# A change to a kernel

A Trainium2 kernel in raw Bass. Each change is traced through the code before it is run; then its result is given, and at the end why.

## The inputs

The reference program's inputs, by name, type and shape:

~~~text
x: float32 [4, 256, 256]
ctx_1024: float32 [4, 256, 128]
L0_xattn_in_proj_w: float32 [256, 128]
L0_xattn_conv_w: float32 [256, 1, 4]
L0_xattn_conv_b: float32 [256]
L0_xattn_x_proj_w: float32 [40, 256]
L0_xattn_dt_proj_w: float32 [256, 8]
L0_xattn_dt_proj_b: float32 [256]
L0_xattn_A_log: float32 [256, 16]
L0_xattn_D: float32 [256]
L0_ffn_w_gate: float32 [1024, 256]
L0_ffn_w_up: float32 [1024, 256]
L0_ffn_w_down: float32 [256, 1024]
L1_xattn_Wq: float32 [128, 128]
L1_xattn_bq: float32 [128]
L1_xattn_Wk: float32 [128, 128]
L1_xattn_bk: float32 [128]
L1_ffn_w_fc: float32 [1024, 256]
L1_ffn_w_proj: float32 [256, 1024]
~~~

## The kernel

This version passes the check below. Parts that the changes do not touch are left out, as marked.

~~~python
from contextlib import ExitStack
import numpy as np
import concourse.bass as bass
from concourse import mybir
F32 = mybir.dt.float32
BF16 = mybir.dt.bfloat16
ALU = mybir.AluOpType
ACT = mybir.ActivationFunctionType
AX = mybir.AxisListType
P = 128
B, L, D = 4, 256, 256
T = L // P
C = 128
NST = 16
# ... lines 15 to 17 left out
NQ = 4
QUADS = NST // NQ
STEPS = QUADS * T
SPOTS = 3 * STEPS
ROUND = 12582912.0
QB = 128.0
# ... lines 24 to 29 stand in the diff
        def sb(name, shape, dt=F32):
            return ctx.enter_context(nc.sbuf_tensor(name, shape, dt))
        def ps(name):
            return ctx.enter_context(nc.psum_tensor(name, [P, 512], F32))
        def sem(name):
            return ctx.enter_context(nc.semaphore(name))
        X = sb("X", [P, B, T, D])
        CT = sb("CT", [P, B, TAPS - 1 + L])
# ... lines 38 to 43 left out
        ALOG = sb("ALOG", [P, T, NST])
        AEXP = sb("AEXP", [P, T, NST])
        ANEG = sb("ANEG", [P, T, NST])
# ... lines 47 to 78 left out
        ZN = sb("ZN", [P, T, L])
# ... lines 80 to 91 left out
        X1 = X2 = X3 = XR
# ... lines 93 to 97 left out
        XN = sb("XN", [P, T, D])
        XQ = sb("XQ", [P, T, D])
        XN2, D3, C3 = XN, XN, XQ
# ... lines 101 to 111 left out
        XM = sb("XM", [P, T, G8, P])
        HA = sb("HA", [P, T, G8, P])
        HB = sb("HB", [P, T, G8, P])
# ... lines 115 to 135 left out
        S1 = sb("S1", [P, T])
        X3T = X2T
        HG = XM[:, :, :, :].rearrange("p t c l -> p t (c l)")
        ST3 = sb("ST3", [P, T, 2, 6])
# ... lines 140 to 145 stand in the diff
        NG2 = sb("NG2", [P, T])
        GI2 = sb("GI2", [P, T])
        GN2 = sb("GN2", [P, T])
        S2 = sb("S2", [P, T])
        NG = sb("NG", [P, T])
        HC = HB[:, :, :, :].rearrange("p t c l -> p t (c l)")
# ... lines 152 to 158 left out
        d_ctx = [sem(f"d_ctx{b}") for b in range(B)]
        d_x = [sem(f"d_x{b}") for b in range(B)]
        d_in, d_cw, d_xp, d_dtw, d_vec, d_alog = (sem(n) for n in (
            "d_in", "d_cw", "d_xp", "d_dtw", "d_vec", "d_alog"))
        d_qk, d_eye, d_had, d_sel = (sem(n) for n in ("d_qk", "d_eye", "d_had", "d_sel"))
        d_w = [sem(f"d_w{i}") for i in range(5)]
        d_out = [sem(f"d_out{b}") for b in range(B)]
        s_const = sem("s_const")
        s_wconv = sem("s_wconv")
        s_aneg = sem("s_aneg")
        s_aexp = sem("s_aexp")
# ... lines 170 to 193 left out
        s_zn = sem("s_zn")
# ... lines 195 to 238 left out
        s_xn2 = sem("s_xn2")
# ... lines 240 to 245 left out
        s_c3 = sem("s_c3")
        s_x3T = sem("s_x3T")
        s_x3Ts = sem("s_x3Ts")
        s_fc = sem("s_fc")
        s_h = sem("s_h")
        s_st3 = sem("s_st3")
        s_rs3 = sem("s_rs3")
        s_mr3 = sem("s_mr3")
        s_hd = sem("s_hd")
        s_gm2 = sem("s_gm2")
        s_hc = sem("s_hc")
        s_hT = sem("s_hT")
# ... lines 258 to 262 left out
        def _(sync):
            for b in range(B):
                sync.dma_start(CT[:, b, TAPS - 1:], ctxT[:, b, :]).then_inc(d_ctx[b], 16)
                if b == 0:
# ... lines 267 to 273 left out
                    sync.dma_start(ALOG[:, :, :], alog).then_inc(d_alog, 16)
                    sync.dma_start(SELC[:, :], sel).then_inc(d_sel, 16)
                sync.dma_start(X[:, b, :, :], x[:, b, :, :]).then_inc(d_x[b], 16)
# ... lines 277 to 287 left out
            for b in range(B):
# ... lines 289 to 291 left out
            for b in range(B):
                sync.wait_ge(d_out[b], 16 * T)
        @block.tensor
        def _(pe):
            def prep_conv(b):
# ... lines 297 to 309 left out
            def prep_xdbl(b):
                pe.wait_ge(s_u, b + 1)
                pe.wait_ge(d_xp, 16)
                for c in range(T):
                    mm = pe.matmul(PA[0:104, 0:L], XPW[:, c, :], U2[:, b % 2, c, :],
                                   start=(c == 0), stop=(c == T - 1))
                mm.then_inc(s_xdbl, 1)
            def prep_dt(b):
                pe.wait_ge(s_xd, b + 1)
                pe.wait_ge(d_dtw, 16)
                for c in range(T):
                    mm = pe.matmul(PA[:, c * L:(c + 1) * L], DTW[96:104, c * P:(c + 1) * P],
                                   XD[96:104, :], start=True, stop=True)
                mm.then_inc(s_dtp, 1)
            def bcast_b(b, q):
# ... lines 325 to 334 left out
            def bcast_c(b, q):
# ... lines 336 to 342 left out
            def attn_qk(b):
                pe.wait_ge(d_qk, 64)
                nb = min(b + 2, B)
                pe.wait_ge(s_relu, 2 * nb)
# ... lines 347 to 353 left out
            def attn_energy(b):
                pe.wait_ge(s_qk, 2 * (b + 1))
                for t in range(T):
                    mm = pe.matmul(PA[:, t * L:(t + 1) * L], QK[:, 0, t * P:(t + 1) * P], QK[:, 1, :],
                                   start=True, stop=True)
                mm.then_inc(s_en, 1)
            def attn_turn(b):
                pe.wait_ge(s_pn, 2 * (b + 1))
                for c in range(T):
                    for t in range(T):
                        mm = pe.transpose(PA[:, c * L + t * P:c * L + (t + 1) * P],
                                          PN[:, t, c * P:(c + 1) * P], EYE[:, :])
                mm.then_inc(s_pT, 1)
            def weight_sums(first, n):
                pe.wait_ge(s_wabs, first + n)
                pe.wait_ge(s_const, 4)
                if first:
                    pe.wait_ge(s_wsc, 5)
                pe.matmul(R[0][:, 0:n], ONES[:, :], WSUM[:, first:first + n],
                          start=True, stop=True).then_inc(s_wtot, 1)
            def turn_y(b):
# ... lines 375 to 382 left out
            def turn_q1(b):
# ... lines 384 to 390 left out
            def gate_up(b, j):
# ... lines 392 to 407 left out
            def turn_x(b, j):
# ... lines 409 to 418 left out
            def hadamard(b, j):
# ... lines 420 to 436 left out
            def turn_q2(b, t):
                pe.wait_ge(s_q2, 2 * b + t + 1)
                pe.wait_ge(s_yq, 4 * b + 2 * t + (2 if t == 0 else 1))
                r = R[t][:, :].bitcast(BF16)
                for c in range(G8):
                    mm = pe.transpose(r[:, c * P:(c + 1) * P], Q2[:, t, c * P:(c + 1) * P], EYEB[:, :])
                mm.then_inc(s_q2T, 1)
            def down(b, t):
# ... lines 445 to 453 left out
            def turn_x2(b):
                pe.wait_ge(s_xn2, 2 * (b + 1))
                pe.wait_ge(s_q2Ts, 2 * (b + 1))
                for c in range(T):
                    for t in range(T):
                        j = (c * T + t) * P
                        mm = pe.transpose(R[0][:, j:j + P], XN2[:, t, c * P:(c + 1) * P], EYE[:, :])
                mm.then_inc(s_x2T, 1)
            def attend(b):
# ... lines 463 to 469 left out
            def turn_x3(b):
                pe.wait_ge(s_c3, b + 1)
                for c in range(T):
                    for t in range(T):
                        j = (c * T + t) * P
                        mm = pe.transpose(R[2][:, j:j + P], C3[:, t, c * P:(c + 1) * P], EYE[:, :])
                mm.then_inc(s_x3T, 1)
            def fc(b, j):
# ... lines 478 to 489 left out
            def turn_h(b, j):
                t, i = j // 2, j % 2
                pe.wait_ge(s_hc, 2 * b + t + 1)
# ... lines 493 to 496 left out
                for c in range(4):
                    mm = pe.transpose(R[(1, 2, 0, 1)[j]][:, c * P:(c + 1) * P],
                                      HC[:, t, (4 * i + c) * P:(4 * i + c + 1) * P], EYE[:, :])
                mm.then_inc(s_hT, 1)
            def project(b, t):
                pe.wait_ge(s_hTs, 4 * b + 2 * t + 2)
                for c in range(G8):
# ... lines 504 to 586 stand in the diff
                act.wait_ge(s_conv, b + 1)
                act.wait_ge(d_vec, 48)
                act.wait_ge(s_wconv, 3)
# ... lines 590 to 596 left out
            def prep_xd(b):
                act.wait_ge(s_xdbl, b + 1)
                if b > 0:
                    act.wait_ge(s_dtp, b)
                    act.wait_ge(s_parts, 4 * b)
                act.activation(XD[:, :], PA[0:104, 0:L], ACT.Copy, scale=0.5).then_inc(s_xd, 1)
            def prep_exp(b):
# ... lines 604 to 610 left out
                act.activation(EB[:, :, :], EB[:, :, :], ACT.Exp, scale=-1.0).then_inc(s_e, 1)
            def prep_ln(b):
                act.wait_ge(s_w1e, 2 * b + 1)
                if b > 0:
                    act.wait_ge(s_dt, 2 * b)
                act.activation(LNB[:, :, :], WB[:, :, :], ACT.Ln).then_inc(s_ln, 1)
            def prep_z(b):
                act.wait_ge(s_zn, 2 * (b + 1))
                if b > 0:
                    act.wait_ge(s_sz, b)
                act.activation(ZTH[:, :, :], ZN[:, :, :], ACT.Tanh, scale=0.5).then_inc(s_zth, 1)
            def decay(b, s):
                g = STEPS * b + s
                q, c = s // T, s % T
                if s == 0:
                    act.wait_ge(s_dt, 2 * b + 1)
                    if b == 0:
                        act.wait_ge(s_aneg, 1)
# ... lines 629 to 631 left out
                for n in range(NQ):
                    i = act.activation(DA[:, g % NDA, n, 1:L], DT[:, b % 2, c, 1:L], ACT.Exp,
                                       scale=ANEG[:, c, NQ * q + n:NQ * q + n + 1])
                i.then_inc(s_da, 1)
            def attn_qk(b):
                act.wait_ge(s_pqk, b + 1)
                if b > 0:
                    act.wait_ge(s_en, b)
                for i in range(2):
                    act.activation(QK[:, i, :], PA[:, i * L:(i + 1) * L], ACT.Identity,
                                   bias=BQK[:, i:i + 1]).then_inc(s_qk, 1)
            def attn_exp(b):
# ... lines 644 to 649 left out
            def attn_copy(b):
                act.wait_ge(s_pT, b + 1)
                if b > 1:
                    act.wait_ge(s_pxm, b - 1)
                act.activation(AT[:, b % 2, :, :], PA[:, :].rearrange("p (c l) -> p c l", c=T),
                               ACT.Copy).then_inc(s_AT, 1)
# ... lines 656 to 659 left out
            def weight_abs(i):
                act.wait_ge(d_w[i], 16)
                if i:
                    act.wait_ge(s_wabs, i)
                act.activation(WABS, weight_src(i), ACT.Abs,
                               accum_out=WSUM[:, i:i + 1]).then_inc(s_wabs, 1)
            def weight_round(i):
                act.wait_ge(s_wsc, 5 if i < 3 else 10)
                act.activation(weight_src(i), weight_src(i), ACT.Identity, bias=ROUNDC[:, 0:1],
                               scale=WREC[:, i:i + 1]).then_inc(s_wrnd, 1)
            def copy_q1(b):
                act.wait_ge(s_qT, b + 1)
                if b > 0:
                    act.wait_ge(s_gu, 4 * b)
                act.activation(QT[:, :, :, :].rearrange("p a b c -> p (a b c)"),
                               R[1][:, 0:256].bitcast(BF16), ACT.Copy).then_inc(s_qTs, 1)
            def gate_tanh(b, j):
# ... lines 677 to 682 left out
            def copy_x(b, j):
# ... lines 684 to 689 left out
            def quant_y(b, j):
# ... lines 691 to 696 left out
            def copy_q2(b, t):
                act.wait_ge(s_q2T, 2 * b + t + 1)
                if b > 0:
                    act.wait_ge(s_dn, 2 * b)
                act.activation(Q2T[:, t, :, :].rearrange("p c l -> p (c l)"), R[t][:, :].bitcast(BF16),
                               ACT.Copy).then_inc(s_q2Ts, 1)
            def copy_x2(b):
                act.wait_ge(s_x2T, b + 1)
                if b > 0:
                    act.wait_ge(s_pxm, b)
                act.activation(X2T[:, :, :, :].rearrange("p a b c -> p (a b c)"), R[0][:, :],
                               ACT.Copy).then_inc(s_x2Ts, 1)
            def copy_x3(b):
                act.wait_ge(s_x3T, b + 1)
                if b > 0:
                    act.wait_ge(s_fc, 4 * b)
                act.activation(X3T[:, :, :, :].rearrange("p a b c -> p (a b c)"), R[2][:, :],
                               ACT.Copy).then_inc(s_x3Ts, 1)
            def gelu(b, j):
                t, i = j // 2, j % 2
                act.wait_ge(s_fc, 4 * b + j + 1)
                if b > 0:
                    act.wait_ge(s_hd, 2 * b)
                act.activation(HG[:, t, i * 512:(i + 1) * 512], R[j % 3][:, :], ACT.Gelu,
                               scale=S1[:, t:t + 1]).then_inc(s_h, 1)
            def copy_h(b, j):
                t, i = j // 2, j % 2
                act.wait_ge(s_hT, 4 * b + j + 1)
                if b > 0:
                    act.wait_ge(s_pj, 2 * b)
# ... lines 727 to 810 stand in the diff
                for t in range(T):
                    dve.bn_stats(STT[:, i, t, :], src[:, t, :]).then_inc(s_lnst[i], 1)
                for t in range(T):
                    dve.wait_ge(s_lnst[i], 5 * b + t + 1)
                    dve.bn_aggr(MV[:, i, t, :], STT[:, i, t, :]).then_inc(s_lnst[i], 1)
                dve.wait_ge(s_lnst[i], 5 * b + 4)
                dve.tensor_scalar(VE[:, i, :], MV[:, i, :, 1], scale, add, ALU.mult, ALU.add)\
                    .then_inc(s_lnst[i], 1)
            def norm_rows(i, b, src, dst, done):
                dve.wait_ge(s_rstd[i], b + 1)
                for t in range(T):
                    dve.tensor_scalar(dst[:, t, :], src[:, t, :], MV[:, i, t, 0:1], RS[:, i, t:t + 1],
                                      ALU.subtract, ALU.mult).then_inc(done, 1)
            def prep_u(b):
                dve.wait_ge(s_act, 4 * (b + 1))
                if b > 1:
                    dve.wait_ge(s_v, 3 * (b - 1))
                dve.scalar_tensor_tensor(out=U2[:, b % 2, :, :], in0=TH[:, :, :], scalar=1.0,
                                         in1=CACC[:, :, :], op0=ALU.add, op1=ALU.mult).then_inc(s_u, 1)
            def prep_split(b):
                pt = PARTS[:, b % 2, :]
                dve.wait_ge(s_xd, b + 1)
                if b > 1:
                    dve.wait_ge(s_cb, QUADS * (b - 1))
                dve.tensor_copy(pt, XD[0:96, :]).then_inc(s_parts, 1)
                dve.wait_ge(s_parts, 4 * b + 1)
                dve.tensor_tensor(R1, XD[0:96, :], pt, ALU.subtract).then_inc(s_parts, 1)
# ... lines 838 to 841 left out
                dve.tensor_tensor(pt[64:96, :], R1[64:96, :], pt[64:96, :], ALU.subtract).then_inc(s_parts, 1)
            def prep_softplus1(b):
                dve.wait_ge(s_ax, 2 * (b + 1))
                for c in range(T):
                    dve.tensor_scalar(RELU[:, c, :], PA[:, c * L:(c + 1) * L], VEC[:, 1, c:c + 1], 0.0,
                                      ALU.add, ALU.max).then_inc(s_relu, 1)
                dve.wait_ge(s_e, b + 1)
                dve.tensor_scalar(WB[:, :, :], EB[:, :, :], 1.0, None, ALU.add).then_inc(s_w1e, 1)
                dve.wait_ge(s_w1e, 2 * b + 1)
                dve.scalar_tensor_tensor(out=RES[:, :, :], in0=WB[:, :, :], scalar=-1.0, in1=EB[:, :, :],
                                         op0=ALU.add, op1=ALU.subtract).then_inc(s_w1e, 1)
                dve.wait_ge(s_w1e, 2 * b + 2)
                dve.wait_ge(s_relu, 2 * b + 2)
                dve.tensor_tensor(RELU[:, :, :], RELU[:, :, :], RES[:, :, :], ALU.subtract).then_inc(s_res, 1)
            def prep_softplus2(b):
                dve.wait_ge(s_ln, b + 1)
                dve.wait_ge(s_res, b + 1)
                if b > 1:
                    dve.wait_ge(s_da, STEPS * (b - 1))
                dve.tensor_tensor(DT[:, b % 2, :, :], LNB[:, :, :], RELU[:, :, :], ALU.add).then_inc(s_dt, 1)
                dve.wait_ge(s_dt, 2 * b + 1)
                dve.scalar_tensor_tensor(out=DTU[:, b % 2, :, :], in0=DT[:, b % 2, :, :], scalar=0.5,
                                         in1=U2[:, b % 2, :, :], op0=ALU.mult, op1=ALU.mult).then_inc(s_dt, 1)
            def prep_sz(b):
                dve.wait_ge(s_zth, b + 1)
                dve.scalar_tensor_tensor(out=SZ[:, b % 2, :, :], in0=ZTH[:, :, :], scalar=1.0,
                                         in1=ZN[:, :, :], op0=ALU.add, op1=ALU.mult).then_inc(s_sz, 1)
            def drive(b, s):
                g, q, c = STEPS * b + s, s // T, s % T
                dve.wait_ge(s_dt, 2 * (b + 1))
                dve.wait_ge(s_bb, QUADS * b + q + 1)
                if g >= NH:
                    dve.wait_ge(s_z, g - NH + 1)
                dve.tensor_tensor(H[:, g % NH, :, :], BB[:, :, :],
                                  DTU[:, b % 2, c, :].unsqueeze(1).to_broadcast([P, NQ, L]),
                                  ALU.mult).then_inc(s_dbu, 1)
            def scan(b, s):
# ... lines 879 to 882 left out
                dve.tensor_tensor_scan(hh, DA[:, g % NDA, :, :].rearrange("p n l -> p (n l)"), hh, 0.0,
                                       ALU.mult, ALU.add).then_inc(s_scan, 1)
            def read_out(b, s):
                g, q = STEPS * b + s, s // T
                dve.wait_ge(s_scan, g + 1)
                dve.wait_ge(s_cb, QUADS * b + q + 1)
# ... lines 889 to 893 left out
            def attn_max(b):
                dve.wait_ge(s_en, b + 1)
                if b > 0:
                    dve.wait_ge(s_ex, 2 * b)
                dve.tensor_reduce(NMX[:, :], PA[:, :].rearrange("p (t l) -> p t l", t=T), AX.X, ALU.max,
                                  negate=True).then_inc(s_mx, 1)
            def attn_norm(b):
# ... lines 901 to 908 left out
            def weight_scales(first, n):
# ... lines 910 to 929 left out
            def weight_ternary(i):
# ... lines 931 to 937 left out
            def gate_y(b):
# ... lines 939 to 941 left out
                for c in range(T):
                    dve.scalar_tensor_tensor(out=YS[:, c, :], in0=U2[:, b % 2, c, :], scalar=HALF[:, 1, c:c + 1],
                                             in1=YS[:, c, :], op0=ALU.mult, op1=ALU.add).then_inc(s_v, 1)
                dve.wait_ge(s_v, 3 * b + 2)
                dve.wait_ge(s_sz, b + 1)
                dve.tensor_tensor(V2[:, :, :], YS[:, :, :], SZ[:, b % 2, :, :], ALU.mult).then_inc(s_v, 1)
            def rows_x1(b):
# ... lines 949 to 954 left out
            def quant1(b):
# ... lines 956 to 963 left out
                dve.tensor_scalar(AMC[:, :], AM[:, :], EPS0, None, ALU.max).then_inc(s_am, 1)
                dve.wait_ge(s_am, a + 2)
                dve.reciprocal(RC[:, :], AMC[:, :]).then_inc(s_am, 1)
                dve.tensor_scalar(GAH[:, :], AMC[:, :], WSC[:, 0:1], None, ALU.mult).then_inc(s_am, 1)
                dve.tensor_scalar(KA[:, :], AMC[:, :], WSC[:, 1:2], None, ALU.mult).then_inc(s_am, 1)
                dve.wait_ge(s_am, a + 5)
                dve.tensor_scalar(QS[:, :], RC[:, :], QB, None, ALU.mult).then_inc(s_am, 1)
                dve.tensor_tensor(KK[:, :], KA[:, :], AMC[:, :], ALU.mult).then_inc(s_am, 1)
# ... lines 972 to 980 left out
            def gated(b, j):
# ... lines 982 to 984 left out
                dve.scalar_tensor_tensor(out=SG[:, j % 2, :], in0=TG[:, j % 2, :], scalar=1.0,
                                         in1=R[(2 * j + 2) % 3][:, :], op0=ALU.add, op1=ALU.mult)\
# ... lines 987 to 990 left out
                dve.tensor_tensor(XM[:, t, 4 * i:4 * i + 4, :], SG[:, j % 2, :].rearrange("p (c l) -> p c l", c=4),
                                  R[(2 * j + 3) % 3][:, :].rearrange("p (c l) -> p c l", c=4), ALU.mult)\
                    .then_inc(s_xm, 1)
            def stage_b(b, t):
# ... lines 995 to 999 left out
                dve.tensor_tensor(o[:, :, 0, :], a[:, :, 0, :], a[:, :, 1, :], ALU.add).then_inc(s_hB, 1)
                dve.tensor_tensor(o[:, :, 1, :], a[:, :, 0, :], a[:, :, 1, :], ALU.subtract).then_inc(s_hB, 1)
            def scales2(b, t):
                n = 10 * b + 5 * t
                for i in range(2):
                    j = 2 * t + i
                    dve.wait_ge(s_Y, 4 * b + j + 1)
                    dve.tensor_reduce(AM2[:, t, i:i + 1], R[(2, 0, 1, 2)[j]][:, :], AX.X, ALU.max,
# ... lines 1008 to 1013 left out
                dve.tensor_scalar(AMT[:, t:t + 1], AMX[:, t:t + 1], KK[:, t:t + 1], EPS0, ALU.mult, ALU.max)\
# ... lines 1015 to 1017 left out
                dve.tensor_scalar(DSC[:, t:t + 1], AMT[:, t:t + 1], WSC[:, 2:3], None, ALU.mult)\
                    .then_inc(s_qs2, 1)
                dve.wait_ge(s_qs2, n + 4)
                dve.tensor_scalar(QS2[:, t:t + 1], RC2[:, t:t + 1], KK[:, t:t + 1], QB, ALU.mult, ALU.mult)\
                    .then_inc(s_qs2, 1)
            def quant2(b, t):
                dve.wait_ge(s_yq, 4 * b + 2 * t + 2)
                if b > 0:
                    dve.wait_ge(s_q2T, 2 * b)
                dve.tensor_scalar(Q2[:, t, :], YQ[:, t, :], ROUND, QB - 1, ALU.subtract, ALU.min)\
                    .then_inc(s_q2, 1)
            def rows_x2(b):
                for t in range(T):
                    dve.wait_ge(s_dn, 2 * b + t + 1)
                    dve.scalar_tensor_tensor(out=X2[:, t, :], in0=R[2 if t == 0 else 0][:, 0:D],
                                             scalar=DSC[:, t:t + 1], in1=X1[:, t, :], op0=ALU.mult,
# ... lines 1034 to 1039 stand in the diff
                                  ALU.add).then_inc(s_x3, 1)
                dve.wait_ge(s_x3, b + 1)
                norm_stats(3, b, X3, 1.0 + EPS1, EPS0 * EPS1)
            def scales3(b):
                norm_rows(3, b, X3, D3, s_d3)
# ... lines 1045 to 1049 left out
                dve.tensor_reduce(GM[:, :], D3[:, :, :], AX.X, ALU.max, apply_absolute_value=True)\
# ... lines 1051 to 1053 left out
                dve.tensor_scalar(NG[:, :], GM[:, :], -1.0, None, ALU.mult).then_inc(s_gm, 1)
                dve.wait_ge(s_gm, a + 3)
                dve.tensor_tensor(GN[:, :], GM[:, :], GI[:, :], ALU.mult).then_inc(s_gm, 1)
                dve.wait_ge(s_gm, a + 4)
                dve.tensor_scalar(S1[:, :], GN[:, :], WMEAN[:, 3:4], None, ALU.mult).then_inc(s_gm, 1)
                for t in range(T):
                    i = dve.tensor_scalar(C3[:, t, :], D3[:, t, :], GM[:, t:t + 1], NG[:, t:t + 1],
                                          ALU.min, ALU.max)
                i.then_inc(s_c3, 1)
            def hidden_stats(b, j):
                t, i = j // 2, j % 2
                dve.wait_ge(s_h, 4 * b + j + 1)
                dve.bn_stats(ST3[:, t, i, :], HG[:, t, i * 512:(i + 1) * 512]).then_inc(s_st3, 1)
            def hidden_norm(b, t):
# ... lines 1068 to 1073 stand in the diff
                dve.wait_ge(s_hd, 2 * b + t + 1)
                dve.tensor_reduce(GM2[:, t:t + 1], HD[:, t, :], AX.X, ALU.max, apply_absolute_value=True)\
                    .then_inc(s_gm2, 1)
                dve.wait_ge(s_gm2, n + 1)
                dve.tensor_scalar(NG2[:, t:t + 1], GM2[:, t:t + 1], -1.0, None, ALU.mult).then_inc(s_gm2, 1)
                dve.reciprocal(GI2[:, t:t + 1], GM2[:, t:t + 1]).then_inc(s_gm2, 1)
                dve.wait_ge(s_gm2, n + 3)
                dve.tensor_tensor(GN2[:, t:t + 1], GM2[:, t:t + 1], GI2[:, t:t + 1], ALU.mult).then_inc(s_gm2, 1)
# ... lines 1082 to 1087 stand in the diff
                if b > 1:
                    dve.wait_ge(d_out[b - 2], 16 * T)
                dve.scalar_tensor_tensor(out=XO[:, b % 2, t, :], in0=R[2 if t == 0 else 0][:, 0:D],
                                         scalar=S2[:, t:t + 1], in1=X3[:, t, :], op0=ALU.mult,
                                         op1=ALU.add).then_inc(s_o, 1)
# ... lines 1093 to 1096 left out
            dve.wait_ge(d_in, 16)
            dve.wait_ge(d_cw, 16)
            dve.tensor_tensor(WCONV[:, :, :], CW, INW[:, :].unsqueeze(1).to_broadcast([P, TAPS, D]),
                              ALU.mult).then_inc(s_wconv, 1)
# ... lines 1101 to 1196 stand in the diff
                g, q, c = STEPS * b + s, s // T, s % T
                pool.wait_ge(s_z, g + 1)
                if q == 1:
                    if b > 0:
                        pool.wait_ge(s_fold, 4 * (b - 1) + 2 * c + 1)
                    pool.tensor_tensor(ACC[:, c, :, :], Z[:, (g - T) % NZ, :, :], Z[:, g % NZ, :, :],
                                       ALU.add).then_inc(s_acc, 1)
                else:
                    pool.wait_ge(s_acc, 6 * b + s - 3)
                    pool.tensor_tensor(ACC[:, c, :, :], ACC[:, c, :, :], Z[:, g % NZ, :, :],
                                       ALU.add).then_inc(s_acc, 1)
            def fold(b, c):
                pool.wait_ge(s_acc, 6 * b + 5 + c)
                pool.tensor_tensor(FOLD[:, c, :, :], ACC[:, c, 0:2, :], ACC[:, c, 2:4, :], ALU.add)\
# ... lines 1211 to 1214 left out
                pool.tensor_tensor(YS[:, c, :], FOLD[:, c, 0, :], FOLD[:, c, 1, :], ALU.add).then_inc(s_fold, 1)
            def stage_a(b, t):
                pool.wait_ge(s_xm, 4 * b + 2 * t + 2)
                if b > 0:
                    pool.wait_ge(s_hB, 4 * b)
                for i, op in enumerate((ALU.add, ALU.subtract)):
                    pool.tensor_tensor(HA[:, t, 4 * i:4 * i + 4, :], XM[:, t, 0:4, :], XM[:, t, 4:8, :], op)\
                        .then_inc(s_hA, 1)
            def hidden_rows(b, t):
# ... lines 1224 to 1272 stand in the diff
    import concourse.bacc as bacc
    from concourse.bass_utils import run_bass_kernel_spmd
    a = {k: np.asarray(v) for k, v in inputs.items()}
    def rows(v):
        return v.reshape(B, T, P, -1).transpose(2, 0, 1, 3)
# ... lines 1278 to 1313 left out
    feed, args = {}, []
    for name in _NAMES:
        v = np.ascontiguousarray(arrays[name])
        feed[f"in_{name}"] = v
        args.append(nc.dram_tensor(f"in_{name}", v.shape, mybir.dt.from_np(v.dtype), kind="ExternalInput").ap())
    args.append(nc.dram_tensor("out_0", (P, B, T, D), F32, kind="ExternalOutput").ap())
# ... lines 1320 to 1323 left out
~~~

## The check

Each version is built for the chip and then run in the instruction-level simulator with its race detector on. The run must end, and the outputs must be finite and agree with the reference within bounds. A version can fail by a data race, a semaphore race, a deadlock, NaN or inf, wrong values, a read of memory that it has not written, or a refusal by the build. The simulator fills memory that was never written with NaN and refuses most reads of bytes that still belong to an earlier tile.

## Change 1, to the kernel above

~~~diff
--- before.py
+++ after.py
@@ -24,6 +24,30 @@
 EPS0 = 1e-5
 EPS1 = 1e-6
 G8 = FF // P
+SP = {
+    "conv": -20, "xdbl": -18, "dt": -16,
+    "bb": [0, 2, 8, 14], "cb": [0, 5, 11, 17],
+    "qk": 13, "energy": 15, "turn_p": 20,
+    "turn_y": 28, "turn_q1": 30, "gate_up": [30, 32, 33, 34],
+    "turn_x": [36, 36, 38, 38], "hadamard": [36, 38, 38, 39], "turn_q2": [41, 42], "down": [41, 42],
+    "turn_x2": 44, "attend": 44, "turn_x3": 46, "fc": [46, 47, 48, 49],
+    "turn_h": [50, 50, 51, 51], "project": [50, 51],
+    "wsum": [13, 19],
+    "act": -20, "xd": -18, "exp": -16, "ln": -14, "zt": -7,
+    "decay": [-1, -1, 0, 3, 6, 9, 12, 15],
+    "aqk": 13, "aexp": 17, "acopy": 21,
+    "copy_q1": 30, "tanh": [30, 32, 33, 34], "copy_x": [36, 36, 38, 38], "quant_y": [39, 39, 40, 40],
+    "copy_q2": [41, 42], "copy_x2": 44, "copy_x3": 46, "gelu": [47, 47, 48, 49], "copy_h": [50, 50, 51, 51],
+    "wabs": [8, 9, 10, 15, 16], "wround": [17, 18, 19, 21, 22],
+    "u": -18, "split": -16, "sp1": -15, "sp2": -13, "zs": -13, "zr": -8, "sz": -5,
+    "amax": 16, "anorm": 19,
+    "gate_y": 28, "x1": 29, "quant1": 30, "gated": [32, 33, 34, 35], "stage_b": [36, 38],
+    "scales2": [39, 40], "quant2": [41, 42], "x2": 43, "x2r": 44, "x3": 45, "scales3": 46,
+    "hstats": [48, 48, 49, 49], "hnorm": [48, 49], "hrange": [49, 50], "hclip": [49, 50], "out": [51, 51],
+    "wscale": [14, 20], "wter": [18, 19, 20, 22, 23],
+    "sum": [None, None, 10, 11, 16, 17, 22, 23], "fold": [25, 25],
+    "root": [-13, 29, 43, 45], "stage_a": [34, 36], "hrows": [48, 49],
+}
 def build(nc, x, ctxT, inproj, convw, convb, xprojT, dtprojT, dtb, alog, dskip, wgate, wup, wdown,
           wq, wk, bq, bk, wfc, wproj, eye, had, sel, out):
     with ExitStack() as ctx:
@@ -140,6 +164,7 @@
         MV3 = sb("MV3", [P, T, 2])
         VE3 = sb("VE3", [P, T])
         RS3 = sb("RS3", [P, T])
+        NM3 = sb("NM3", [P, T])
         MR3 = sb("MR3", [P, T])
         HD = HA[:, :, :, :].rearrange("p t c l -> p t (c l)")
         GM2 = sb("GM2", [P, T])
@@ -504,83 +529,31 @@
                     mm = pe.matmul(R[2 if t == 0 else 0][:, 0:D], HT[:, t, c, :], WPR[:, c, :],
                                    start=(c == 0), stop=(c == G8 - 1))
                 mm.then_inc(s_pj, 1)
-            prep_conv(0)
-            prep_xdbl(0)
-            prep_dt(0)
+            plan = [(bcast_b, SP["bb"][q], q) for q in range(QUADS)]
+            plan += [(bcast_c, SP["cb"][q], q) for q in range(QUADS)]
+            plan += [(prep_conv, SP["conv"]), (prep_xdbl, SP["xdbl"]), (prep_dt, SP["dt"]),
+                     (attn_qk, SP["qk"]), (attn_energy, SP["energy"]), (attn_turn, SP["turn_p"])]
+            plan += [(turn_h, SP["turn_h"][j], j) for j in range(4)]
+            plan += [(project, SP["project"][t], t) for t in range(T)]
+            plan += [(turn_y, SP["turn_y"]), (turn_q1, SP["turn_q1"])]
+            plan += [(gate_up, SP["gate_up"][j], j) for j in range(4)]
+            plan += [(turn_x, SP["turn_x"][j], j) for j in range(4)]
+            plan += [(hadamard, SP["hadamard"][j], j) for j in range(4)]
+            for t in range(T):
+                plan += [(turn_q2, SP["turn_q2"][t], t), (down, SP["down"][t], t)]
+            plan += [(turn_x2, SP["turn_x2"]), (attend, SP["attend"]), (turn_x3, SP["turn_x3"])]
+            plan += [(fc, SP["fc"][j], j) for j in range(4)]
             pe.wait_ge(d_eye, 16)
             pe.wait_ge(s_eyeb, 1)
-            for it in range(B + 2):
-                b, nb, pb, tb = it, it + 1, it - 1, it - 2
-                for k in range(SPOTS):
-                    if b < B and k == 0:
-                        bcast_b(b, 0)
-                        bcast_c(b, 0)
-                    if b < B and k % 6 == 2 and k // 6 + 1 < QUADS:
-                        bcast_b(b, k // 6 + 1)
-                    if b < B and k % 6 == 5 and k // 6 + 1 < QUADS:
-                        bcast_c(b, k // 6 + 1)
-                    if nb < B:
-                        if k == 4:
-                            prep_conv(nb)
-                        if k == 6:
-                            prep_xdbl(nb)
-                        if k == 8:
-                            prep_dt(nb)
-                    if b < B:
-                        if k == 13:
-                            attn_qk(b)
-                        if k == 15:
-                            attn_energy(b)
-                        if k == 20:
-                            attn_turn(b)
-                    if it == 0:
-                        if k == 13:
-                            weight_sums(0, 3)
-                        if k == 19:
-                            weight_sums(3, 2)
-                    if 0 <= tb < B:
-                        if k == 0:
-                            turn_h(tb, 0)
-                            turn_h(tb, 1)
-                        if k == 1:
-                            turn_h(tb, 2)
-                            turn_h(tb, 3)
-                        if k == 2:
-                            project(tb, 0)
-                        if k == 3:
-                            project(tb, 1)
-                    if 0 <= pb < B:
-                        if k == 4:
-                            turn_y(pb)
-                        if k == 6:
-                            turn_q1(pb)
-                            gate_up(pb, 0)
-                        if k in (8, 9, 10):
-                            gate_up(pb, k - 7)
-                        if k == 12:
-                            turn_x(pb, 0)
-                            turn_x(pb, 1)
-                            hadamard(pb, 0)
-                        if k == 14:
-                            turn_x(pb, 2)
-                            hadamard(pb, 1)
-                            turn_x(pb, 3)
-                            hadamard(pb, 2)
-                        if k == 15:
-                            hadamard(pb, 3)
-                        if k == 17:
-                            turn_q2(pb, 0)
-                            down(pb, 0)
-                        if k == 18:
-                            turn_q2(pb, 1)
-                            down(pb, 1)
-                        if k == 20:
-                            turn_x2(pb)
-                            attend(pb)
-                        if k == 22:
-                            turn_x3(pb)
-                            for j in range(4):
-                                fc(pb, j)
+            for u in range(-SPOTS, SPOTS * (B + 2)):
+                if u == SP["wsum"][0]:
+                    weight_sums(0, 3)
+                if u == SP["wsum"][1]:
+                    weight_sums(3, 2)
+                for fn, spot, *args in plan:
+                    b, r = divmod(u - spot, SPOTS)
+                    if r == 0 and 0 <= b < B:
+                        fn(b, *args)
         @block.scalar
         def _(act):
             def prep_act(b):
@@ -727,84 +700,32 @@
                 act.activation(HT[:, t, 4 * i:4 * i + 4, :], R[(1, 2, 0, 1)[j]][:, :].rearrange(
                     "p (c l) -> p c l", c=4), ACT.Copy).then_inc(s_hTs, 1)
             act.wait_ge(d_alog, 16)
-            prep_act(0)
-            prep_xd(0)
-            prep_exp(0)
-            act.activation(AEXP[:, :, :], ALOG[:, :, :], ACT.Exp).then_inc(s_aexp, 1)
-            prep_ln(0)
-            prep_z(0)
+            plan = [(prep_act, SP["act"]), (prep_xd, SP["xd"]), (prep_exp, SP["exp"])]
+            plan += [(decay, SP["decay"][n], n) for n in range(STEPS)]
+            plan += [(prep_ln, SP["ln"]), (prep_z, SP["zt"]),
+                     (attn_qk, SP["aqk"]), (attn_exp, SP["aexp"]), (attn_copy, SP["acopy"])]
+            plan += [(copy_h, SP["copy_h"][j], j) for j in range(4)]
+            plan += [(copy_q1, SP["copy_q1"])]
+            plan += [(gate_tanh, SP["tanh"][j], j) for j in range(4)]
+            plan += [(copy_x, SP["copy_x"][j], j) for j in range(4)]
+            plan += [(quant_y, SP["quant_y"][j], j) for j in range(4)]
+            plan += [(copy_q2, SP["copy_q2"][t], t) for t in range(T)]
+            plan += [(copy_x2, SP["copy_x2"]), (copy_x3, SP["copy_x3"])]
+            plan += [(gelu, SP["gelu"][j], j) for j in range(4)]
             act.wait_ge(s_const, 4)
-            for it in range(B + 2):
-                b, nb, pb, tb = it, it + 1, it - 1, it - 2
-                if b < B:
-                    decay(b, 0)
-                    decay(b, 1)
-                for k in range(SPOTS):
-                    if b < B and k % 3 == 0 and k // 3 + 2 < STEPS:
-                        decay(b, k // 3 + 2)
-                    if nb < B:
-                        if k == 4:
-                            prep_act(nb)
-                        if k == 6:
-                            prep_xd(nb)
-                        if k == 8:
-                            prep_exp(nb)
-                        if k == 10:
-                            prep_ln(nb)
-                        if k == 17:
-                            prep_z(nb)
-                    if b < B:
-                        if k == 13:
-                            attn_qk(b)
-                        if k == 17:
-                            attn_exp(b)
-                        if k == 21:
-                            attn_copy(b)
-                    if it == 0:
-                        if k in (8, 9, 10):
-                            weight_abs(k - 8)
-                        if k in (15, 16):
-                            weight_abs(k - 12)
-                        if k in (17, 18, 19):
-                            weight_round(k - 17)
-                        if k in (21, 22):
-                            weight_round(k - 18)
-                    if 0 <= tb < B:
-                        if k == 0:
-                            copy_h(tb, 0)
-                            copy_h(tb, 1)
-                        if k == 1:
-                            copy_h(tb, 2)
-                            copy_h(tb, 3)
-                    if 0 <= pb < B:
-                        if k == 6:
-                            copy_q1(pb)
-                            gate_tanh(pb, 0)
-                        if k in (8, 9, 10):
-                            gate_tanh(pb, k - 7)
-                        if k == 12:
-                            copy_x(pb, 0)
-                            copy_x(pb, 1)
-                        if k == 14:
-                            copy_x(pb, 2)
-                            copy_x(pb, 3)
-                        if k == 15:
-                            quant_y(pb, 0)
-                            quant_y(pb, 1)
-                        if k == 16:
-                            quant_y(pb, 2)
-                            quant_y(pb, 3)
-                        if k == 17:
-                            copy_q2(pb, 0)
-                        if k == 18:
-                            copy_q2(pb, 1)
-                        if k == 20:
-                            copy_x2(pb)
-                        if k == 22:
-                            copy_x3(pb)
-                        if k == 23:
-                            for j in range(4):
-                                gelu(pb, j)
+            for u in range(-SPOTS, SPOTS * (B + 2)):
+                if u == -1:
+                    act.wait_ge(d_alog, 16)
+                    act.activation(AEXP[:, :, :], ALOG[:, :, :], ACT.Exp).then_inc(s_aexp, 1)
+                for i in range(5):
+                    if u == SP["wabs"][i]:
+                        weight_abs(i)
+                    if u == SP["wround"][i]:
+                        weight_round(i)
+                for fn, spot, *args in plan:
+                    b, r = divmod(u - spot, SPOTS)
+                    if r == 0 and 0 <= b < B:
+                        fn(b, *args)
         @block.vector
         def _(dve):
             def norm_stats(i, b, src, scale, add):
@@ -1034,6 +955,8 @@
                                              op1=ALU.add).then_inc(s_x2, 1)
                 dve.wait_ge(s_x2, 2 * (b + 1))
                 norm_stats(2, b, X2, 1.0, EPS0)
+            def x2_rows(b):
+                norm_rows(2, b, X2, XN2, s_xn2)
             def rows_x3(b):
                 dve.wait_ge(s_pxm, b + 1)
                 dve.tensor_tensor(X3[:, :, :], R[1][:, :].rearrange("p (t d) -> p t d", t=T), X2[:, :, :],
@@ -1068,6 +991,7 @@
                 dve.wait_ge(s_st3, 8 * b + 4 + 2 * t)
                 dve.bn_aggr(MV3[:, t, :], ST3[:, t, :, :].rearrange("p a b -> p (a b)")).then_inc(s_st3, 1)
                 dve.wait_ge(s_st3, 8 * b + 5 + 2 * t)
+                dve.tensor_scalar(NM3[:, t:t + 1], MV3[:, t, 0:1], -1.0, None, ALU.mult)
                 dve.tensor_scalar(VE3[:, t:t + 1], MV3[:, t, 1:2], EPS1, None, ALU.add).then_inc(s_st3, 1)
             def hidden_range(b, t):
                 n = 10 * b + 5 * t
@@ -1082,6 +1006,12 @@
                 dve.wait_ge(s_gm2, n + 4)
                 dve.tensor_scalar(S2[:, t:t + 1], GN2[:, t:t + 1], WMEAN[:, 4:5], None, ALU.mult)\
                     .then_inc(s_gm2, 1)
+            def hidden_clip(b, t):
+                dve.wait_ge(s_gm2, 10 * b + 5 * t + 2)
+                if b > 0:
+                    dve.wait_ge(s_hT, 4 * b)
+                dve.tensor_scalar(HC[:, t, :], HD[:, t, :], GM2[:, t:t + 1], NG2[:, t:t + 1],
+                                  ALU.min, ALU.max).then_inc(s_hc, 1)
             def rows_out(b, t):
                 dve.wait_ge(s_pj, 2 * b + t + 1)
                 dve.wait_ge(s_gm2, 10 * b + 5 * t + 5)
@@ -1101,96 +1031,51 @@
             dve.wait_ge(d_vec, 48)
             dve.tensor_scalar(HALF[:, 0, :], VEC[:, 0, :], 0.5, None, ALU.mult).then_inc(s_wconv, 1)
             dve.tensor_scalar(HALF[:, 1, :], VEC[:, 2, :], 0.5, None, ALU.mult).then_inc(s_wconv, 1)
-            dve.wait_ge(d_x[0], 16)
-            norm_stats(0, 0, X[:, 0, :, :], 1.0, EPS0)
-            prep_u(0)
-            prep_split(0)
-            norm_rows(0, 0, X[:, 0, :, :], ZN, s_zn)
             dve.wait_ge(d_sel, 16)
             dve.tensor_copy(SEL[:, :, :], SELC[:, :].unsqueeze(2).to_broadcast([96, 32, P])).then_inc(s_sel, 1)
-            prep_softplus1(0)
-            dve.wait_ge(s_aexp, 1)
-            dve.tensor_scalar(ANEG[:, :, :], AEXP[:, :, :], -1.0, None, ALU.mult).then_inc(s_aneg, 1)
-            prep_softplus2(0)
-            prep_sz(0)
             dve.wait_ge(d_eye, 16)
             dve.tensor_copy(EYEB[:, :], EYE[:, :]).then_inc(s_eyeb, 1)
-            for it in range(B + 2):
-                b, nb, pb, tb = it, it + 1, it - 1, it - 2
-                for k in range(SPOTS):
-                    if b < B:
-                        s = 2 * (k // 6) + k % 2
-                        (drive, scan, read_out)[k % 6 // 2](b, s)
-                    if nb < B:
-                        if k == 6:
-                            prep_u(nb)
-                        if k == 8:
-                            prep_split(nb)
-                        if k == 10:
-                            prep_softplus1(nb)
-                        if k == 12:
-                            prep_softplus2(nb)
-                        if k == 11:
-                            dve.wait_ge(d_x[nb], 16)
-                            norm_stats(0, nb, X[:, nb, :, :], 1.0, EPS0)
-                        if k == 16:
-                            norm_rows(0, nb, X[:, nb, :, :], ZN, s_zn)
-                        if k == 19:
-                            prep_sz(nb)
-                    if b < B:
-                        if k == 16:
-                            attn_max(b)
-                        if k == 19:
-                            attn_norm(b)
-                    if it == 0:
-                        if k == 14:
-                            weight_scales(0, 3)
-                        if k == 20:
-                            weight_scales(3, 2)
-                        if k in (18, 19, 20):
-                            weight_ternary(k - 18)
-                        if k in (22, 23):
-                            weight_ternary(k - 19)
-                    if 0 <= tb < B:
-                        if k == 2:
-                            rows_out(tb, 0)
-                        if k == 3:
-                            rows_out(tb, 1)
-                    if 0 <= pb < B:
-                        if k == 4:
-                            gate_y(pb)
-                        if k == 5:
-                            rows_x1(pb)
-                        if k == 6:
-                            quant1(pb)
-                        if k in (8, 9, 10, 11):
-                            gated(pb, k - 8)
-                        if k == 12:
-                            stage_b(pb, 0)
-                        if k == 14:
-                            stage_b(pb, 1)
-                        if k in (15, 16):
-                            scales2(pb, k - 15)
-                        if k in (17, 18):
-                            quant2(pb, k - 17)
-                        if k == 19:
-                            rows_x2(pb)
-                        if k == 20:
-                            norm_rows(2, pb, X2, XN2, s_xn2)
-                        if k == 21:
-                            rows_x3(pb)
-                        if k == 22:
-                            scales3(pb)
-                        if k == 23:
-                            for j in range(4):
-                                hidden_stats(pb, j)
-                            hidden_norm(pb, 0)
-                            hidden_norm(pb, 1)
-                            hidden_range(pb, 0)
-                            hidden_range(pb, 1)
+            def z_stats(b):
+                dve.wait_ge(d_x[b], 16)
+                norm_stats(0, b, X[:, b, :, :], 1.0, EPS0)
+            def z_rows(b):
+                norm_rows(0, b, X[:, b, :, :], ZN, s_zn)
+            plan = []
+            for n in range(STEPS):
+                k = 6 * (n // 2) + n % 2
+                plan += [(drive, k, n), (scan, k + 2, n), (read_out, k + 4, n)]
+            plan += [(prep_u, SP["u"]), (prep_split, SP["split"]), (prep_softplus1, SP["sp1"]),
+                     (prep_softplus2, SP["sp2"]), (z_stats, SP["zs"]), (z_rows, SP["zr"]), (prep_sz, SP["sz"]),
+                     (attn_max, SP["amax"]), (attn_norm, SP["anorm"])]
+            plan += [(rows_out, SP["out"][t], t) for t in range(T)]
+            plan += [(gate_y, SP["gate_y"]), (rows_x1, SP["x1"]), (quant1, SP["quant1"])]
+            plan += [(gated, SP["gated"][j], j) for j in range(4)]
+            plan += [(stage_b, SP["stage_b"][t], t) for t in range(T)]
+            plan += [(scales2, SP["scales2"][t], t) for t in range(T)]
+            plan += [(quant2, SP["quant2"][t], t) for t in range(T)]
+            plan += [(rows_x2, SP["x2"]), (x2_rows, SP["x2r"]), (rows_x3, SP["x3"]), (scales3, SP["scales3"])]
+            plan += [(hidden_stats, SP["hstats"][j], j) for j in range(4)]
+            for t in range(T):
+                plan += [(hidden_norm, SP["hnorm"][t], t), (hidden_range, SP["hrange"][t], t),
+                         (hidden_clip, SP["hclip"][t], t)]
+            for u in range(-SPOTS, SPOTS * (B + 2)):
+                if u == -1:
+                    dve.wait_ge(s_aexp, 1)
+                    dve.tensor_scalar(ANEG[:, :, :], AEXP[:, :, :], -1.0, None, ALU.mult).then_inc(s_aneg, 1)
+                if u == SP["wscale"][0]:
+                    weight_scales(0, 3)
+                if u == SP["wscale"][1]:
+                    weight_scales(3, 2)
+                for i in range(5):
+                    if u == SP["wter"][i]:
+                        weight_ternary(i)
+                for fn, spot, *args in plan:
+                    b, r = divmod(u - spot, SPOTS)
+                    if r == 0 and 0 <= b < B:
+                        fn(b, *args)
         @block.gpsimd
         def _(pool):
-            def inverse_root(i, b):
+            def root(b, i):
                 pool.wait_ge(s_lnst[i], 5 * (b + 1))
                 pool.tensor_tensor(RS[:, i, :], VE[:, i, :], MHALF[:, 0:T], ALU.pow).then_inc(s_rstd[i], 1)
             def sum_step(b, s):
@@ -1224,49 +1109,24 @@
                 pool.wait_ge(s_st3, 8 * b + 6 + 2 * t)
                 pool.tensor_tensor(RS3[:, t:t + 1], VE3[:, t:t + 1], MHALF[:, 0:1], ALU.pow).then_inc(s_rs3, 1)
                 pool.wait_ge(s_rs3, 2 * b + t + 1)
+                pool.tensor_tensor(MR3[:, t:t + 1], NM3[:, t:t + 1], RS3[:, t:t + 1], ALU.mult).then_inc(s_mr3, 1)
+                pool.wait_ge(s_mr3, 2 * b + t + 1)
                 if b > 0:
                     pool.wait_ge(s_hc, 2 * b)
-                pool.tensor_scalar(HD[:, t, :], HG[:, t, :], MV3[:, t, 0:1], RS3[:, t:t + 1],
-                                   ALU.subtract, ALU.mult).then_inc(s_hd, 1)
-            def hidden_clip(b, t):
-                pool.wait_ge(s_gm2, 10 * b + 5 * t + 2)
-                if b > 0:
-                    pool.wait_ge(s_hT, 4 * b)
-                pool.tensor_scalar(HC[:, t, :], HD[:, t, :], GM2[:, t:t + 1], NG2[:, t:t + 1],
-                                   ALU.min, ALU.max).then_inc(s_hc, 1)
+                pool.tensor_scalar(HD[:, t, :], HG[:, t, :], RS3[:, t:t + 1], MR3[:, t:t + 1],
+                                   ALU.mult, ALU.add).then_inc(s_hd, 1)
             pool.memset(MHALF[:, :], -0.5).then_inc(s_mhalf, 1)
             pool.wait_ge(s_mhalf, 1)
-            inverse_root(0, 0)
-            for it in range(B + 2):
-                b, nb, pb, tb = it, it + 1, it - 1, it - 2
-                for k in range(SPOTS):
-                    if b < B:
-                        s = 2 * (k // 6) + k % 2
-                        if k % 6 // 2 == 2 and s >= T:
-                            sum_step(b, s)
-                    if k == 11 and nb < B:
-                        inverse_root(0, nb)
-                    if 0 <= tb < B:
-                        if k == 0:
-                            hidden_clip(tb, 0)
-                            hidden_clip(tb, 1)
-                    if 0 <= pb < B:
-                        if k == 1:
-                            fold(pb, 0)
-                            fold(pb, 1)
-                        if k == 5:
-                            inverse_root(1, pb)
-                        if k == 10:
-                            stage_a(pb, 0)
-                        if k == 12:
-                            stage_a(pb, 1)
-                        if k == 19:
-                            inverse_root(2, pb)
-                        if k == 21:
-                            inverse_root(3, pb)
-                        if k == 23:
-                            hidden_rows(pb, 0)
-                            hidden_rows(pb, 1)
+            plan = [(sum_step, SP["sum"][n], n) for n in range(T, STEPS)]
+            plan += [(fold, SP["fold"][c], c) for c in range(T)]
+            plan += [(root, SP["root"][i], i) for i in range(4)]
+            plan += [(stage_a, SP["stage_a"][t], t) for t in range(T)]
+            plan += [(hidden_rows, SP["hrows"][t], t) for t in range(T)]
+            for u in range(-SPOTS, SPOTS * (B + 2)):
+                for fn, spot, *args in plan:
+                    b, r = divmod(u - spot, SPOTS)
+                    if r == 0 and 0 <= b < B:
+                        fn(b, *args)
 _NAMES = ["x", "ctxT", "inproj", "convw", "convb", "xprojT", "dtprojT", "dtb", "alog", "dskip", "wgate", "wup",
           "wdown", "wq", "wk", "bq", "bk", "wfc", "wproj", "eye", "had", "sel"]
 def kernel(**inputs):
~~~

### Trace

1. The diff, hunk by hunk.
   - Hunk 1 adds the table `SP`, one absolute spot per stage, no memory.
   - Hunk 2 adds `NM3 = sb("NM3", [P, T])`, 8 bytes a partition.
   - Hunk 3 replaces the PE schedule with `plan` and a loop over `u` (PA, R banks, all PE semaphores).
   - Hunk 4 does the same on ScalarE (AEXP, ALOG, DA, QK, HG and others).
   - Hunk 5 adds `x2_rows`.
   - Hunk 6 writes `NM3` in `hidden_norm`, without an increment.
   - Hunk 7 brings `hidden_clip` to VectorE (HC, HD, GM2, NG2, `s_hc`).
   - Hunk 8 replaces the VectorE schedule.
   - Hunk 9 renames the root helper to `root(b, i)`.
   - Hunk 10 rewrites `hidden_rows` (MR3, `s_mr3`, HD) and the GpSimd schedule.

2. How does the dispatcher order things? `b, r = divmod(u - spot, SPOTS)`, with SPOTS = 3 * 8 = 24, and `if r == 0 and 0 <= b < B`. A stage with spot 48 runs for batch 0 at u = 48, batch 1 at u = 72, batch 3 at u = 120. The loop runs from -24 to 143, so the largest spot, 51, ends at u = 123, inside it. The smallest, -20, starts inside it too. Within one `u`, stages are issued in list order. No stage is dropped.

3. Prologue. At u = -1 ScalarE issues the Exp into AEXP before `decay(0, 0)`, whose spot is also -1. VectorE waits `s_aexp >= 1` at u = -1 and then increments `s_aneg`; `decay` waits `s_aneg >= 1`. Neither engine waits on something behind itself here. `root(0, 0)` is at -13 and `z_stats(0)` at -13 on another queue, with `norm_rows` at -8 waiting `s_rstd`. That chain moves forward. MHALF is written and waited for before the loop.

4. Does moving softplus for batch 1 from k = 10 and 12 to u = 9 and 11 upset PA? `prep_dt(1)` is at -16 + 24 = 8, `prep_softplus1(1)` at 9 reads PA, and `attn_qk(0)` at 13 waits `s_relu >= 2 * nb` = 4. The four RELU increments for batches 0 and 1 exist by u = 9, so the wait is both reachable and protective.

5. Is `NM3` published? VectorE writes `NM3[:, t:t + 1]`, then VE3 with `.then_inc(s_st3, 1)`, and GpSimd waits `s_st3 >= 8 * b + 6 + 2 * t` before reading it. The Trainium skill's PSUM page says VectorE's queue is strict FIFO, and its VectorE page describes the pipeline flush before the next op starts, so the later increment stands behind the NM3 write; the flush alone would not be a visibility fence, but here the read comes after a semaphore from the younger instruction. NM3 reads MV3 after `s_st3 >= 8 * b + 5 + 2 * t`, which is the aggregate's increment. For batch 1 the overwrite follows `hidden_range(0, t)`, which waited `s_hd`, whose increment follows the GpSimd read. The new buffer is ordered.

6. Are the new GpSimd operands legal? MR3 is -mean * rs, then HD = HG * rs + MR3, which is (HG - mean) * rs, the same value. All operands are SBUF. MR3 is waited for by `s_mr3 >= 2 * b + t + 1`, counting one per call. This closes.

7. `hidden_clip` on VectorE waits `s_gm2 >= 10 * b + 5 * t + 2`. The increments for t = 0 are max, negation, reciprocal, product, S2, so five each. NG2 must be complete: the value 2 is met by negation, the second increment in a FIFO. `hidden_range` at 49 precedes `hidden_clip` at 49 in the list. The operands are SBUF.

8. The stages at the end of the pipe are now spread: `"hstats": [48, 48, 49, 49]`, `"hnorm": [48, 49]`. Are the counts of `s_st3` still reached in time? Increments per batch: four from `hidden_stats` (`dve.bn_stats(...).then_inc(s_st3, 1)`), and two per `hidden_norm` (`bn_aggr` and VE3), in total 8, which agrees with the factor 8 * b. All are on the VectorE queue.
   The wait opening `hidden_norm` is `dve.wait_ge(s_st3, 8 * b + 4 + 2 * t)`, unchanged and standing as context.

9. By hand for batch 0, u = 48, VectorE in list order: `hidden_stats(0, 0)` brings `s_st3` to 1, `hidden_stats(0, 1)` to 2. `hidden_stats` with j = 2 and 3 has spot 49: 48 - 49 = -1 gives b = -1, so it is skipped. Next comes `hidden_norm(0, 0)` with spot 48: it waits `s_st3 >= 4`. The value is 2.
   The missing two increments come from `hidden_stats(0, 2)` and `(0, 3)`, issued at u = 49, behind that wait on the same queue.

10. Could some other increment rescue it? The only printed increments of `s_st3` are the three above, all VectorE; GpSimd's `hidden_rows` only waits on it. In the old schedule all four `hidden_stats` stood at k = 23 before `hidden_norm(pb, 0)`, so 4 was reached at once. The old count depended on that order, and the new spots break it. VectorE stops for good; GpSimd then stands at `s_st3 >= 6`, PE's `turn_h` at `s_hc`, and sync at `d_out[0]`.

11. Does anything fail before u = 48? `sum` spots 10, 11, 16, 17, 22, 23, `fold` at 25, `stage_a` at 34 and 36, `gated` at 32 to 35, `scales2` at 39 and 40 all equal the old it, k pairs. `fc` at 46 to 49 against `gelu` at 47, 47, 48, 49 keeps each producer at or before its consumer. `turn_x3` at 46 waits `s_c3`, made by `scales3` at 46 from earlier data. The waits inside the functions are unchanged, so moving `decay(b, 0)` to -1 is covered by its own ring waits, some of whose lines are left out. No earlier fault is seen.

12. Weighing: the NM3 write without an increment closes by the VE3 increment behind it. The `s_st3` wait for 4 with only 2 issued ahead is certain on every schedule, for batch 0. The forecast is a hang of VectorE at `hidden_norm(0, 0)`, with the other engines piling up behind it.

Verdict before the run: it deadlocks (chance of passing: 3 in 100).

### Result

The version deadlocked.

~~~text
DeadlockException: Deadlock detected!
simulate(): machine quiescent with 29 timeline(s) still parked — deadlock:
  core 0 I-1450: parked on SemWait { wait: SyncWait { sync_type: semaphore, id: 224, ant_name: Some("s_hT"), wait_mode: sem_ge_imm, wait_value: Some(1), wait_reg: None }, receive_overhead_ns: 8 }
  core 0 I-2304: parked on SemWait { wait: SyncWait { sync_type: semaphore, id: 218, ant_name: Some("s_st3"), wait_mode: sem_ge_imm, wait_value: Some(4), wait_reg: None }, receive_overhead_ns: 7 }
[cut]
~~~

## Trying a fix

Step 9 found it: the `s_st3` line, I-2304, wait value 4, is `hidden_norm(0, 0)`; I-1450, `s_hT` 1, is `copy_h(0, 0)` starving behind it. All three `s_st3` waits need per-half counts, and `turn_h` a bank wait that the old count implied.

~~~diff
--- before.py
+++ after.py
@@ -516,4 +516,5 @@
                 t, i = j // 2, j % 2
                 pe.wait_ge(s_hc, 2 * b + t + 1)
+                pe.wait_ge(s_h, 4 * b + min(j + 2, 4))
                 if j < 3:
                     pe.wait_ge(s_h, 4 * b + (2, 3, 4)[j])
@@ -989,7 +990,7 @@
                 dve.bn_stats(ST3[:, t, i, :], HG[:, t, i * 512:(i + 1) * 512]).then_inc(s_st3, 1)
             def hidden_norm(b, t):
-                dve.wait_ge(s_st3, 8 * b + 4 + 2 * t)
+                dve.wait_ge(s_st3, 8 * b + 2 + 4 * t)
                 dve.bn_aggr(MV3[:, t, :], ST3[:, t, :, :].rearrange("p a b -> p (a b)")).then_inc(s_st3, 1)
-                dve.wait_ge(s_st3, 8 * b + 5 + 2 * t)
+                dve.wait_ge(s_st3, 8 * b + 3 + 4 * t)
                 dve.tensor_scalar(NM3[:, t:t + 1], MV3[:, t, 0:1], -1.0, None, ALU.mult)
                 dve.tensor_scalar(VE3[:, t:t + 1], MV3[:, t, 1:2], EPS1, None, ALU.add).then_inc(s_st3, 1)
@@ -1107,5 +1108,5 @@
                         .then_inc(s_hA, 1)
             def hidden_rows(b, t):
-                pool.wait_ge(s_st3, 8 * b + 6 + 2 * t)
+                pool.wait_ge(s_st3, 8 * b + 4 + 4 * t)
                 pool.tensor_tensor(RS3[:, t:t + 1], VE3[:, t:t + 1], MHALF[:, 0:1], ALU.pow).then_inc(s_rs3, 1)
                 pool.wait_ge(s_rs3, 2 * b + t + 1)
~~~

Per half the counts become 2, 3, 4 and 6, 7, 8, matching the issue order. The first half no longer waits for `gelu` 2, which reads `R[2]`, written by `turn_h` 1; the `s_h` wait, 3 there, restores that order. `gelu` depends on no `turn_h` of its batch, so no cycle arises. The remaining risk is a race that the hang hid, perhaps in left-out lines. Chance of passing: 82 in 100.

The patched version passed the check.

The run confirms that the per-half counts end the hang and that no other fault shows in the check; the patched version was not run on a chip. It cures the fault and keeps the spread spots. "All three `s_st3` waits need per-half counts" is too strong: `"hnorm": [49, 49]` would meet the old counts, with `hidden_norm(0, 0)` issued one spot later (not run). The try is wrong that `turn_h` needs a bank wait and that the added `s_h` line restores an order. The context lines of the patch, `if j < 3:` and `pe.wait_ge(s_h, 4 * b + (2, 3, 4)[j])`, already wait for the same counts. At `j` = 3 the `s_hc` wait implies the fourth `gelu`, since `hidden_clip(b, 1)` stands behind `hidden_stats(b, 3)` on the VectorE queue. The added line therefore orders nothing new, and the three changed `s_st3` waits are the cure.

## Why change 1 failed

A wait on an in-order queue can be met only by increments issued ahead of it or coming from elsewhere. The message names a wait for 4 on `s_st3`; that only 2 increments are issued ahead of it comes from the code. Before the change, the four `hidden_stats` calls at k == 23 protected `hidden_norm`. A chip would hang too; the Trainium skill's page on debugging hangs lists unsatisfiable semaphore waits as a cause (not run).

The trace in hindsight. The forecast of a deadlock was right, and step 9 decided it. Recounted, the eight increments of step 8 hold. Step 1 miscounts: the diff has nine hunks, with the `root` rename in the eighth beside the VectorE schedule, and `hidden_rows` with the GpSimd schedule in the ninth. Step 11's "The waits inside the functions are unchanged" is too broad, since `hidden_rows` gains a wait on `s_mr3`, as step 6 says. The forecast rests on neither. Step 10's "sync at `d_out[0]`" rests on left-out lines in the output loop and is a guess. So is its "PE's `turn_h` at `s_hc`": at u = 50 PE issues `bcast_b(2, 1)` before `turn_h(0, 0)`, and the waits of `bcast_b` are left out. The printed part of the message names neither wait. Step 11 also leans on left-out ring waits of `decay`. The first result settles only that no other fault stopped the run before that wait. The patched version leaves the NM3 write without an increment and passes, so the check bears out step 5's reliance on the VE3 increment behind it.

To carry over. When a batch of calls is split over schedule spots, recount every absolute wait on a semaphore that those calls increment: the increments issued ahead of the wait on its own queue, together with those that other queues can make without it, must reach its value in the new order.
